# A change to a kernel

A Trainium2 kernel in raw Bass. Each change is traced through the code before it is run; then its result is given, and at the end why.

## The inputs

The reference program's inputs, by name, type and shape:

~~~text
x: float32 [4, 256, 256]
fside_BxSxS_0: float32 [4, 256, 256]
cond_512: float32 [4, 64]
L0_cond_w: float32 [256]
L0_cond_u: float32 [256]
L0_ffn_weight1: bfloat16 [704, 256]
L0_ffn_weight2: bfloat16 [704, 256]
L0_ffn_weight3: bfloat16 [256, 704]
L1_cond_w: float32 [256]
L1_cond_u: float32 [256]
L1_ffn_router_w: float32 [256, 8]
L1_ffn_gate_w: float32 [8, 256, 256]
L1_ffn_up_w: float32 [8, 256, 256]
L1_ffn_down_w: float32 [8, 256, 256]
L1_ffn_shared_gate_w: float32 [256, 256]
L1_ffn_shared_up_w: float32 [256, 256]
L1_ffn_shared_down_w: float32 [256, 256]
L2_cond_w: float32 [256]
L2_cond_u: float32 [256]
L2_ffn_w_gate: float32 [1024, 256]
L2_ffn_w_up: float32 [1024, 256]
L2_ffn_w_down: float32 [256, 1024]
L2_ffn_ln_weight: float32 [1024]
L3_cond_w: float32 [256]
L3_cond_u: float32 [256]
L3_ffn_ln1_w: float32 [256]
L3_ffn_ln2_w: float32 [256]
L3_ffn_wq: float32 [256, 2048]
L3_ffn_wk: float32 [256, 2048]
L3_ffn_wv: float32 [256, 2048]
L3_ffn_wo: float32 [2048, 256]
L3_ffn_gate_w: float32 [16, 256]
L3_ffn_eg_w: float32 [16, 176, 256]
L3_ffn_eu_w: float32 [16, 176, 256]
L3_ffn_ed_w: float32 [16, 256, 176]
L3_ffn_sg_w: float32 [352, 256]
L3_ffn_su_w: float32 [352, 256]
L3_ffn_sd_w: float32 [256, 352]
~~~

## The kernel

This version passes the check below. Parts that the changes do not touch are left out, as marked.

~~~python
from contextlib import ExitStack
import concourse.bass as bass
from concourse import mybir
F32 = mybir.dt.float32
F32R = mybir.dt.float32r
BF16 = mybir.dt.bfloat16
ALU = mybir.AluOpType
ACT = mybir.ActivationFunctionType
AX = mybir.AxisListType
P = 128
BATCH, SEQ, D = 4, 256, 256
T = BATCH * SEQ
KD = D // P
W = 512
NCH = KD * T // W
LAYERS = 4
# ... lines 17 to 23 left out
BLOCK, SUPER = 64, 32
FF0 = 704
ROWS12 = 2 * FF0 // P
NB = FF0 * D // BLOCK
NSB = NB // SUPER
COLS12 = ROWS12 * D
COLS3 = KD * FF0
F0_TILES = [(f * P, min(P, FF0 - f * P)) for f in range((FF0 + P - 1) // P)]
class Kit:
    def __init__(self, nc):
        self.nc, self.numbers = nc, []
    def numbered(self, name):
        self.numbers.append(self.nc.alloc_semaphore(name=name))
        return self.numbers[-1]
    def clear(self):
        self.nc.clear_and_free_semaphores(self.numbers)
def halves(ap):
    return ap.rearrange("p h t -> p (h t)")
def make_kept(nc, k, sb):
    k.X = sb("X", [P, KD, T], F32)
    k.XC = sb("XC", [P, KD, T], F32)
    k.ONES = sb("ONES", [P, P], F32)
    k.IDB = sb("IDB", [P, P], BF16)
    k.IDF = sb("IDF", [P, P], F32)
def make_gain(nc, k, sb, sem):
    k.V = sb("V", [P, KD, T], F32)
    k.VG = k.V
    k.EK = sb("EK", [P, KD, T], F32)
    k.EKV = sb("EKV", [P, KD, T], F32)
    k.EUK = {layer: sb(f"EUK{layer}", [P, KD, T], F32) for layer in (2, 3)}
    k.GAIN = sb("GAIN", [P, 2, KD, T], F32)
    k.DEC = sb("DEC", [P, LAYERS * KD * BATCH], F32)
# ... lines 56 to 61 stand in the diff
    k.g_w = sem("g_w")
    k.g_scan = sem("g_scan")
    k.g_sum = sem("g_sum")
    k.g_add = sem("g_add")
    k.g_rec = sem("g_rec")
    k.g_done = sem("g_done")
def chunk(t, j):
    return halves(t)[:, bass.ds(j * W, W)]
def gain_layer(c):
    return c // NCH, c % NCH
def gain_summed(c):
    return c // NCH == 0
# ... lines 74 to 80 stand in the diff
    layer, j = gain_layer(c)
    if c >= 2:
# ... lines 83 to 88 stand in the diff
    if c >= 1:
        pe.wait_ge(k.g_done, c)
    pe.wait_ge(k.g_scan, 8 * c + 4)
    pe.wait_ge(k.expo, 4 + layer)
    pe.matmul(den[:], k.IDF[:], k.DF[slot][:], start=True, stop=False)
    pe.matmul(den[:], k.IDF[:], k.DB[slot][:], start=False, stop=False)
    pe.matmul(den[:], k.IDF[:], chunk(k.EUK[layer][:], j), start=False, stop=True).then_inc(k.g_sum, 1)
    pe.wait_ge(k.g_scan, 8 * c + 8)
    pe.wait_ge(k.g_w, c + 1)
    pe.matmul(num[:], k.IDF[:], k.NF[slot][:], start=True, stop=False)
    pe.matmul(num[:], k.IDF[:], k.NB[slot][:], start=False, stop=False)
    pe.matmul(num[:], k.IDF[:], k.WV[:, c % 2], start=False, stop=True).then_inc(k.g_sum, 1)
class GainVector:
    def __init__(self, v, k, c):
# ... lines 103 to 110 stand in the diff
            at = self.j * W + s * SEQ
            dec = k.DEC[:, self.at + s:self.at + s + 1]
            v.tensor_tensor_scan(fw[:, s * SEQ:(s + 1) * SEQ], dec.to_broadcast([P, SEQ]),
                                 halves(of[:])[:, at:at + SEQ], 0.0, ALU.mult, ALU.add).then_inc(k.g_scan, 1)
            v.tensor_tensor_scan(bw[:, s * SEQ:(s + 1) * SEQ - 1][:, ::-1], halves(of[:])[:, at + 1:at + SEQ][:, ::-1],
                                 dec.to_broadcast([P, SEQ - 1]), 0.0, ALU.add, ALU.mult).then_inc(k.g_scan, 1)
    def den_scans(self):
        v, k, c = self.v, self.k, self.c
        if gain_free(c):
            v.wait_ge(k.g_done, gain_free(c))
        self.both_ways(k.EK, k.DF[self.slot], k.DB[self.slot])
# ... lines 122 to 144 stand in the diff
        if gain_summed(c):
            v.wait_ge(k.g_sum, 2 * gain_sum_no(c) + 2)
# ... lines 147 to 152 stand in the diff
        if s.res is not None:
            act.wait_ge(s.res, n + 1)
        if n >= 2:
            act.wait_ge(s.xc, n - 1)
        act.activation(s.SG[:, n % 2], chunk(k.X[:], j), ACT.Sigmoid).then_inc(s.sig, 1)
        if XH is not None and n >= 1:
            cond_high(act, k, s, XH, n - 1)
    if XH is not None:
        cond_high(act, k, s, XH, NCH - 1)
def cond_high(act, k, s, XH, n):
    act.wait_ge(s.xc, n + 1)
    act.activation(chunk(XH[:], ORDER[n]), chunk(k.XC[:], ORDER[n]), ACT.Copy).then_inc(s.xh, 1)
def cond_vector(v, k, s, par, acc=None, XH=None, XL=None):
    def residual(n):
        j = ORDER[n]
        v.tensor_tensor(chunk(k.X[:], j), chunk(k.X[:], j), acc[j][:], ALU.add).then_inc(s.res, 1)
    def low(n):
        v.wait_ge(s.xh, n + 1)
        v.tensor_tensor(chunk(XL[:], ORDER[n]), chunk(k.XC[:], ORDER[n]), chunk(XH[:], ORDER[n]).bitcast(F32),
                        ALU.subtract).then_inc(s.xl, 1)
    if acc is not None:
        residual(0)
        residual(1)
    for n, j in enumerate(ORDER):
        if acc is not None and n + 2 < NCH:
            residual(n + 2)
        v.wait_ge(s.sig, n + 1)
        v.tensor_tensor(chunk(k.XC[:], j), s.SG[:, n % 2], chunk(k.GAIN[:, par], j), ALU.mult).then_inc(s.xc, 1)
        if XL is not None and n >= 1:
            low(n - 1)
    if XL is not None:
        low(NCH - 1)
# ... lines 185 to 192 left out
def layer0(nc, k, io):
    b12, b3 = COLS12 // BLOCK, COLS3 // BLOCK
    NPAIR = 2 * len(F0_TILES)
# ... lines 196 to 198 left out
    with ExitStack() as ctx:
        def sb(name, shape, dt):
            return ctx.enter_context(nc.sbuf_tensor(name, shape, dt))
        def sem(name):
            return k.numbered(name)
        banks = k.banks
        half_banks = [b[:].bitcast(BF16) for b in banks]
        acc = [banks[4 + j] for j in range(NCH)]
        for layer in (0, 1):
            k.EUK[layer] = sb(f"EUK{layer}", [P, KD, T], F32)
        COND = sb("COND", [P, BATCH, 64], F32)
        WU = sb("WU", [P, LAYERS, 2, KD], F32)
# ... lines 211 to 213 left out
        ew = sb("ew", [P, LAYERS * KD], F32)
        base = sb("base", [P, LAYERS * KD], F32)
# ... lines 216 to 239 left out
        scal_d = nc.dram_tensor("block_max", (3 * NB,), BF16).ap()
        deq_d = nc.dram_tensor("block_scale", (3 * NB,), BF16).ap()
        cond = Cond("l0", sb, sem, residual=False)
        with nc.sbuf_tensor("STEP", [P, RING, COLS12], BF16) as STEP:
            pass
# ... lines 245 to 257 left out
        def _(sp):
# ... lines 259 to 262 left out
            sp.wait_ge(bmax, 2)
            sp.dma_start(scal_d[0:2 * NB].rearrange("(t p b) -> p t b", p=P, b=D // BLOCK),
                         blocks(bm[:, 0:b12], D // BLOCK)).then_inc(s_out, 16)
            sp.dma_start(scal_d[2 * NB:3 * NB].rearrange("(t p b) -> p t b", p=P, b=FF0 // BLOCK),
                         blocks(bm[:, b12:], FF0 // BLOCK)).then_inc(s_out, 16)
            sp.wait_ge(s_out, 32)
            sp.dma_start(q_s[:], scal_d.rearrange("(w p b) -> p w b", w=3, b=SUPER)).then_inc(s_in, 16)
            sp.wait_ge(qs, 12)
            sp.dma_start(deq_d.rearrange("(w p b) -> p w b", w=3, b=SUPER), q_d[:]).then_inc(d_out, 16)
            sp.wait_ge(d_out, 16)
            sp.dma_start(blocks(dq[:, 0:b12], D // BLOCK),
                         deq_d[0:2 * NB].rearrange("(t p b) -> p t b", p=P, b=D // BLOCK)).then_inc(d_in, 16)
            sp.dma_start(blocks(dq[:, b12:], FF0 // BLOCK),
                         deq_d[2 * NB:3 * NB].rearrange("(t p b) -> p t b", p=P, b=FF0 // BLOCK)).then_inc(d_in, 16)
        @block.gpsimd
        def _(pool):
            pool.memset(k.IDB[:], 0.0).then_inc(zeroed, 1)
            pool.memset(k.IDF[:], 0.0).then_inc(zeroed, 1)
            pool.wait_ge(zeroed, 2)
            for m in (k.IDB, k.IDF):
                pool.affine_select(out=m[:], in_=m[:], compare_op=ALU.not_equal, fill=1.0, base=0,
                                   pattern=[[-1, P]], channel_multiplier=1).then_inc(consts, 1)
            pool.memset(k.ONES[:], 1.0).then_inc(consts, 1)
            for t in (*k.NB, *k.DB):
                for s in range(2):
                    pool.memset(t[:, (s + 1) * SEQ - 1:(s + 1) * SEQ], 0.0).then_inc(consts, 1)
            pool.memset(WT12[:, :, ROWS12 * P:].bitcast(F32), 0.0).then_inc(consts, 1)
            pool.wait_ge(k.expo, 3)
            pool.wait_ge(k.g_vg, BATCH)
            for j in range(NCH):
# ... lines 293 to 298 stand in the diff
                          io["cond"].to_broadcast([P, BATCH * 64])).then_inc(ld_c, 16)
            act.dma_start(WU[:], io["wu"]).then_inc(ld_c, 16)
            act.wait_ge(factors, 1)
            act.activation(tf[:], tsum[:], ACT.Sigmoid).then_inc(small, 1)
            act.wait_ge(ld_c, 32)
            act.activation(ew[:].rearrange("p (l h) -> p l h", h=KD), WU[:, :, 0, :], ACT.Exp).then_inc(k.expo, 1)
            act.wait_ge(k.expo, 1)
            act.activation(base[:], ew[:], ACT.Exp, scale=-1.0).then_inc(k.expo, 1)
            act.wait_ge(capped, 1)
            act.activation(halves(k.EK[:]), halves(k.EK[:]), ACT.Exp).then_inc(k.expo, 1)
            act.wait_ge(factors, 3 + BATCH)
            act.wait_ge(capped, 1 + KD * LAYERS)
            for b in range(BATCH):
                t = slice(b * SEQ, (b + 1) * SEQ)
                act.activation(k.VG[:, :, t], k.V[:, :, t], ACT.Copy, scale=k.GF[:, b:b + 1]).then_inc(k.g_vg, 1)
            for l in range(LAYERS):
                act.wait_ge(capped, 1 + KD * (l + 1))
                act.activation(halves(k.EUK[l][:]), halves(k.EUK[l][:]), ACT.Exp).then_inc(k.expo, 1)
            for n, (b, at, cnt, h, t) in enumerate([(2, 0, 8, 0, 0), (3, 0, 3, 0, 8), (3, 3, 5, 1, 0), (4, 0, 6, 1, 5)]):
                act.wait_ge(turned, b - 1)
                act.activation(WT12[:, h, t * P:(t + cnt) * P], half_banks[b][:, at * P:(at + cnt) * P],
                               ACT.Copy).then_inc(wt, 1)
            act.wait_ge(turned, 4)
            act.activation(WT3[:, 0:4, :].rearrange("p f d -> p (f d)"), half_banks[5][:, 0:4 * D], ACT.Copy).then_inc(wt, 1)
            act.wait_ge(turned, 5)
            act.activation(WT3[:, 4, :], half_banks[7][:, 0:D], ACT.Copy).then_inc(wt, 1)
            act.activation(WT3[0:64, 5, :], half_banks[7][0:64, D:2 * D], ACT.Copy).then_inc(wt, 1)
            act.wait_ge(ld_x, 16)
            cond_scalar(act, k, cond, XH)
            def high(q):
# ... lines 329 to 333 left out
            for q in range(NPAIR):
# ... lines 335 to 341 left out
            high(NPAIR - 1)
        @block.vector
        def _(v):
            v.wait_ge(ld_c, 32)
            v.tensor_reduce(tsum[:], COND[:], AX.X, ALU.add).then_inc(factors, 1)
# ... lines 347 to 358 left out
            def caps(layers):
                for l in layers:
                    for h in range(KD):
                        v.tensor_scalar(k.EUK[l][:, h], k.V[:, h], WU[:, l, 1, h:h + 1], 30.0,
                                        ALU.add, ALU.min).then_inc(capped, 1)
            caps(range(LAYERS))
            v.wait_ge(small, 1)
            v.wait_ge(k.expo, 2)
            v.tensor_scalar(dfac[:], tf[:], 0.5, 0.5, ALU.mult, ALU.add).then_inc(factors, 1)
# ... lines 368 to 371 left out
            v.tensor_scalar(k.GF[:], tf[:], 0.2, 0.8, ALU.mult, ALU.add).then_inc(factors, 1)
            def scans(c):
                g = GainVector(v, k, c)
                g.den_scans()
                g.num_scans()
            def divide(c):
                GainVector(v, k, c).divide(banks[6][:], banks[7][:])
# ... lines 379 to 387 left out
            v.wait_ge(k.expo, 3)
# ... lines 389 to 391 left out
            divide(0)
            v.wait_ge(s_in, 16)
            v.tensor_reduce(q_sum[:], q_s[:], AX.X, ALU.add).then_inc(qs, 1)
            v.wait_ge(qmean, 1)
            v.tensor_scalar(q_mean[:], banks[6][:, 0:3], 1.0 / NB, None, ALU.mult).then_inc(qs, 1)
# ... lines 397 to 410 left out
            v.tensor_scalar(q_r[:], q_y[:], ROUND, ROUND, ALU.add, ALU.subtract).then_inc(qs, 1)
# ... lines 412 to 416 left out
            v.tensor_tensor(q_d[:], q_z[:], each(q_mean[0:NSB]), ALU.add).then_inc(qs, 1)
            scans(1)
            steps(0, COLS12, 0, 8, 11)
            divide(1)
            scans(2)
            steps(0, COLS12, 0, 11, NSTEP)
            divide(2)
            scans(3)
            v.tensor_tensor(blocks(SC[:, COLS12:], BLOCK), blocks(W3, BLOCK),
                            spread(rbm[:, b12:], BLOCK), ALU.mult).then_inc(scaled, 1)
            v.wait_ge(scaled, 3)
            def dequant(at, cols, where):
                for i, c in enumerate(range(0, cols, W)):
                    w = min(W, cols - c)
                    v.scalar_tensor_tensor(blocks(WQ[:, at + c:at + c + w], BLOCK),
                                           blocks(where[i][:, 0:w], BLOCK), NF4_VALUES[0],
                                           spread(dq[:, (at + c) // BLOCK:(at + c + w) // BLOCK], BLOCK),
                                           ALU.add, ALU.mult).then_inc(quant, 1)
            v.wait_ge(summed, NSTEP)
            v.wait_ge(d_in, 32)
            dequant(0, COLS12, banks[0:nb12])
            steps(COLS12, COLS3, NSTEP, 0, 5)
            divide(3)
            steps(COLS12, COLS3, NSTEP, 5, NSTEP)
            v.wait_ge(summed, 2 * NSTEP)
            dequant(COLS12, COLS3, [banks[5], banks[0], banks[1]])
            v.wait_ge(k.g_done, NCH)
            cond_vector(v, k, cond, 0, None, XH, XL)
            def low(q):
                size = F0_TILES[q // 2][1]
# ... lines 447 to 454 stand in the diff
                if q >= 2:
                    v.wait_ge(hlo, q - 1)
                v.tensor_tensor(H[0:size, q % 2], S[0:size, q % 2], banks[2 * (q % 2) + 1][0:size],
# ... lines 458 to 468 stand in the diff
            pe.wait_ge(consts, 12)
            def sum_steps(n, cols, where, i):
                pe.wait_ge(step, n + 1)
                for b, c in enumerate(range(0, cols, W)):
                    w = min(W, cols - c)
                    mm = pe.matmul(where[b][:, 0:w], k.IDB[:], STEP[:, n % RING, c:c + w],
                                   start=(i == 0), stop=(i == NSTEP - 1))
                mm.then_inc(summed, 1)
            for i in range(NSTEP):
                sum_steps(i, COLS12, banks, i)
                if i == 4:
                    gain_tensor(pe, k, 0, banks[6], banks[7])
                if i == 7:
                    pe.wait_ge(qs, 1)
                    pe.wait_ge(k.g_done, 1)
                    pe.matmul(banks[6][:, 0:3], k.ONES[0:NSB], q_sum[:], start=True, stop=True).then_inc(qmean, 1)
                    pe.wait_ge(qs, 2)
                    gain_tensor(pe, k, 1, banks[6], banks[7])
                if i == 10:
                    gain_tensor(pe, k, 2, banks[6], banks[7])
            gain_tensor(pe, k, 3, banks[6], banks[7])
            pe.wait_ge(quant, nb12)
            for i in range(NSTEP):
                sum_steps(NSTEP + i, COLS3, [banks[5], banks[0], banks[1]], i)
            for idx in range(KD * ROWS12):
                h, t = idx // ROWS12, idx % ROWS12
                mm = pe.transpose(half_banks[2 + idx // 8][:, (idx % 8) * P:(idx % 8 + 1) * P],
                                  WQ[:, t * D + h * P:t * D + (h + 1) * P], k.IDB[:])
                if idx % 8 == 7 or idx == KD * ROWS12 - 1:
                    mm.then_inc(turned, 1)
            pe.wait_ge(quant, nb12 + nb3)
            pe.wait_ge(k.g_done, NCH)
# ... lines 501 to 510 left out
                if q == 0:
                    pe.wait_ge(wt, 7)
                pe.wait_ge(cond.xl, 2 * (n + 1))
                if q >= 2:
                    pe.wait_ge(hmul, q - 1)
                for o in range(2):
                    for i, (h, part) in enumerate([(0, XH), (0, XL), (1, XH), (1, XL)]):
                        mm = pe.matmul(banks[2 * (q % 2) + o][:], WT12[:, h, o * FF0 + f0:o * FF0 + f0 + P],
                                       part[:, h, n * W:(n + 1) * W], start=(i == 0), stop=(i == 3))
                mm.then_inc(gate_up, 1)
            def down(q):
                f, n = q // 2, q % 2
                size = F0_TILES[f][1]
                pe.wait_ge(hhi, q + 1)
                pe.wait_ge(hlo, q + 1)
                for m in range(KD):
                    for part in (HH, HL):
                        mm = pe.matmul(acc[2 * m + n][:], WT3[0:size, f, m * P:(m + 1) * P], part[0:size, q % 4],
                                       start=(f == 0 and part is HH), stop=(f == len(F0_TILES) - 1 and part is HL))
                mm.then_inc(down0, 1)
            for q in range(NPAIR + 2):
                if q < NPAIR:
                    up(q)
                if q >= 2:
                    down(q - 2)
LAG = 2
E1 = 8
F1 = 256
WCOLS1 = 3 * KD * F1
UP1, DOWN1 = KD * F1, 2 * KD * F1
# ... lines 541 to 551 stand in the diff
    return PIECES1[STEPS1 + left * j // TILES1:STEPS1 + left * (j + 1) // TILES1]
def layer1(nc, k, io):
    NT = T // P
    with ExitStack() as ctx:
        def sb(name, shape, dt):
            return ctx.enter_context(nc.sbuf_tensor(name, shape, dt))
        def sem(name):
            return k.numbered(name)
        banks = k.banks
        acc = [banks[4 + j] for j in range(NCH)]
        WS = sb("WS1", [P, WCOLS1], F32)
        WE = sb("WE1", [P, E1 * WCOLS1], F32)
        RW = sb("RW1", [P, KD, E1], F32)
        PRIO = sb("PRIO1", [P, E1], F32)
        TILE = sb("TILE1", [P, TILES1, E1], F32)
        BEFORE = sb("BEFORE1", [P, P], BF16)
        ALL = sb("ALL1", [P, P], BF16)
        ONE8 = sb("ONE81", [P, E1], F32)
        ZERO = sb("ZERO1", [P, D], F32)
        top = sb("top1", [P, NT], F32)
        EQ = sb("EQ1", [P, NT, E1], F32)
        KEY = sb("KEY1", [P, NT, E1], F32)
        kmax = sb("kmax1", [P, NT], F32)
        HOT = sb("HOT1", [P, NT, E1], BF16)
        score = sb("score1", [P, NT], F32)
        need = sb("need1", [P, E1], F32)
        tiles = sb("tiles1", [P, E1], F32)
        ends = sb("ends1", [P, E1], F32)
        begin = sb("begin1", [P, E1], F32)
        AT = sb("AT1", [P, NT, E1], F32)
# ... lines 582 to 624 left out
            def load(j):
                if j >= RING1:
                    sp.wait_ge(xt_turned, j - RING1 + 1)
                sp.dma_start(XIN[:, j % RING1], xs_d[j * P:(j + 1) * P]).then_inc(x_in[j % RING1], 16)
            sp.wait_ge(scat, 16 * NT)
            for j in range(RING1):
                load(j)
            for j in range(TILES1):
                if j + RING1 < TILES1:
                    load(j + RING1)
                sp.wait_ge(y, j + 1)
                sp.dma_start(ys_d[j * P:(j + 1) * P], YO[:, j % RING1]).then_inc(y_out[j % RING1], 16)
        @block.gpsimd
        def _(pool):
            pool.memset(ZERO[:], 0.0).then_inc(made, 1)
            for e in range(E1):
                pool.memset(PRIO[:, e:e + 1], float(E1 - e)).then_inc(consts, 1)
            pool.memset(ONE8[:], 1.0).then_inc(consts, 1)
            pool.memset(ALL[:], 1.0).then_inc(consts, 1)
            pool.memset(BEFORE[:], 1.0).then_inc(made, 1)
            pool.wait_ge(made, 2)
            pool.affine_select(out=BEFORE[:], in_=BEFORE[:], compare_op=ALU.is_ge, fill=0.0, base=-1,
                               pattern=[[1, P]], channel_multiplier=-1).then_inc(consts, 1)
            for j in range(TILES1):
                pool.memset(TILE[:, j], float(j)).then_inc(consts, 1)
            for c in range(FIRST_GAIN1, FIRST_GAIN1 + 2):
                gain_pool(pool, k, c)
            pool.wait_ge(zeroed, 16)
            pool.wait_ge(pos, 10)
            for t in range(NT):
# ... lines 655 to 662 stand in the diff
                pool.indirect_dma_start(YG[:, t], None, ys_d, bass.IndirectOffsetOnAxis(ap=SLOT[:, t:t + 1], axis=0)
                                        ).then_inc(y_in[t], 16)
        @block.scalar
        def _(act):
            cond_scalar(act, k, cond)
            act.wait_ge(rt, 1)
            act.activation(score[:], top[:], ACT.Sigmoid).then_inc(sc, 1)
            act.wait_ge(sc, 1)
            act.wait_ge(turned, 1)
            for t in range(NT):
                act.activation(XTOK[:, t], banks[t // 2][:, (t % 2) * D:(t % 2 + 1) * D], ACT.Copy,
                               scale=score[:, t:t + 1]).then_inc(xtok, 1)
            for q in range(4):
                act.wait_ge(s_up, q + 1)
                if q >= 2:
                    act.wait_ge(s_h, q - 1)
                act.activation(SS[:, q % 2], shared_banks[q % 2][0][:], ACT.Silu).then_inc(s_silu, 1)
            def turn(j):
                act.wait_ge(xt_turned, j + 1)
                if j >= 2:
                    act.wait_ge(up, j - 1)
                act.activation(XT[:, j % 2], banks[2][:, 0:KD * P], ACT.Copy).then_inc(xt, 1)
            def product(j):
                act.wait_ge(h_turned, j + 1)
                if j >= 2:
                    act.wait_ge(down, j - 1)
                act.activation(HF[:, j % 2], banks[3][:, 0:F1], ACT.Copy).then_inc(hf, 1)
            def result(j):
                act.wait_ge(down, j + 1)
                if j >= RING1:
# ... lines 693 to 710 left out
        def _(v):
            cond_vector(v, k, cond, 1, acc)
            v.wait_ge(logits, 1)
            v.tensor_reduce(top[:], lg, AX.X, ALU.max).then_inc(rt, 1)
            v.wait_ge(rt, 1)
            v.tensor_tensor(EQ[:], lg, each(top[:]), ALU.is_equal).then_inc(rt, 1)
            v.wait_ge(rt, 2)
            v.wait_ge(consts, E1 + 3 + TILES1)
            v.tensor_tensor(KEY[:], EQ[:], over_tokens(PRIO[:]), ALU.mult).then_inc(rt, 1)
            v.wait_ge(rt, 3)
            v.tensor_reduce(kmax[:], KEY[:], AX.X, ALU.max).then_inc(rt, 1)
            v.wait_ge(rt, 4)
            v.tensor_tensor(HOT[:], KEY[:], each(kmax[:]), ALU.is_equal).then_inc(rt, 1)
            v.wait_ge(hot_sum, 1)
            v.tensor_scalar(need[:], total, 63.5, 1.0 / P, ALU.add, ALU.mult).then_inc(pos, 1)
            v.wait_ge(pos, 1)
            v.tensor_scalar(tiles[:], need[:], ROUND, ROUND, ALU.add, ALU.subtract).then_inc(pos, 1)
            v.wait_ge(pos, 2)
            v.tensor_tensor_scan(ends[:], ONE8[:], tiles[:], 0.0, ALU.mult, ALU.add).then_inc(pos, 1)
            v.wait_ge(pos, 3)
            v.tensor_tensor(begin[:], ends[:], tiles[:], ALU.subtract).then_inc(pos, 1)
            v.tensor_tensor(PAST[:], ends[:].rearrange("p (o e) -> p o e", o=1).to_broadcast([P, TILES1, E1]), TILE[:],
                            ALU.is_le).then_inc(pos, 1)
            v.wait_ge(pos, 4)
            v.scalar_tensor_tensor(AT[:], over_tokens(begin[:]), float(P), rank, ALU.mult, ALU.add).then_inc(pos, 1)
            v.wait_ge(pos, 5)
            v.tensor_reduce(which[:], PAST[:], AX.X, ALU.add).then_inc(pos, 1)
            v.wait_ge(pos, 6)
            v.tensor_tensor(AT[:], AT[:], HOT[:], ALU.mult).then_inc(pos, 1)
            v.wait_ge(pos, 8)
            v.tensor_reduce(place[:], AT[:], AX.X, ALU.add).then_inc(pos, 1)
# ... lines 742 to 768 stand in the diff
            pe.wait_ge(r_in, 16)
            for t in range(NT):
                for i in range(KD):
                    mm = pe.matmul(lg[:, t], k.XC[:, i, t * P:(t + 1) * P], RW[:, i], start=(i == 0), stop=(i == KD - 1))
            mm.then_inc(logits, 1)
            for t in range(NT):
                for i in range(KD):
                    mm = pe.transpose(banks[t // 2][:, (t % 2) * D + i * P:(t % 2) * D + (i + 1) * P],
                                      k.XC[:, i, t * P:(t + 1) * P], k.IDF[:])
            mm.then_inc(turned, 1)
            def shared_up(q):
                f, n = q // 2, q % 2
                for o in range(2):
                    for i in range(KD):
                        at = o * UP1 + i * F1 + f * P
                        mm = pe.matmul(shared_banks[q % 2][o][:], WS[:, at:at + P], k.XC[:, i, n * W:(n + 1) * W],
                                       start=(i == 0), stop=(i == KD - 1))
                mm.then_inc(s_up, 1)
            pe.wait_ge(ws_in, 16)
            shared_up(0)
            pe.wait_ge(rt, 5)
            pe.wait_ge(consts, E1 + 3)
            pe.matmul(rank[:], BEFORE[:], HOT[:], start=True, stop=False, skip_group_check=True)
            for t in range(NT - 1):
                after = HOT[:, t:t + 1].to_broadcast([P, NT - 1 - t, E1])
                pe.matmul(rank[:, t + 1:], ALL[:], after, start=False, stop=(t == NT - 2), skip_group_check=True)
            for t in range(NT):
                mm = pe.matmul(total, ALL[:], HOT[:, t], start=(t == 0), stop=(t == NT - 1), skip_group_check=True)
            mm.then_inc(hot_sum, 1)
# ... lines 798 to 855 left out
            for m in range(KD):
                for n in range(2):
                    if m == 0:
                        pe.wait_ge(y, TILES1 - (TILES1 - 1 - n) % 2)
                    else:
                        pe.wait_ge(k.g_done, LAYERS * NCH)
# ... lines 862 to 873 left out
def layer2(nc, k, io):
    NT = T // P
    with ExitStack() as ctx:
        def sb(name, shape, dt):
            return ctx.enter_context(nc.sbuf_tensor(name, shape, dt))
        def sem(name):
            return k.numbered(name)
# ... lines 881 to 924 left out
        def _(pool):
            pool.wait_ge(wsc, 2)
            pool.tensor_scalar(RAW[:, 2], RAW[:, 2], SW[:, 2:3], ROUND, ALU.mult, ALU.add).then_inc(dround, 1)
# ... lines 928 to 982 left out
        def _(v):
            cond_vector(v, k, cond, 0, [banks[4 + j] for j in range(NCH)])
# ... lines 985 to 995 left out
            for t in range(NT):
                v.tensor_scalar(Q32[:, t], banks[t // 2][:, (t % 2) * D:(t % 2 + 1) * D], SX[:, t:t + 1], ROUND,
                                ALU.mult, ALU.add).then_inc(q32, 1)
# ... lines 999 to 1007 left out
            for m in range(2):
                v.tensor_scalar(RAW[:, m], RAW[:, m], SW[:, m:m + 1], ROUND, ALU.mult, ALU.add).then_inc(wsc, 1)
# ... lines 1010 to 1025 left out
            v.tensor_scalar(ms[:], ss[:], 1.0 / FF2, 1e-6, ALU.mult, ALU.add).then_inc(post, 1)
# ... lines 1027 to 1044 left out
            for t in range(NT):
                v.tensor_scalar(H[:, t], H[:, t], s2[:, t:t + 1], ROUND, ALU.mult, ALU.add).then_inc(hr, 1)
# ... lines 1047 to 1053 left out
        def _(pe):
            pe.wait_ge(cond.xc, NCH)
# ... lines 1056 to 1111 left out
GROUPS = HEADS // 2
GCOL = 512
EPS3 = 1e-6
class Norm:
# ... lines 1116 to 1126 left out
    def scalar(self, act, k):
        act.wait_ge(self.mean, 1)
        act.activation(self.rt[:], self.ms[:], ACT.Sqrt).then_inc(self.root, 1)
        for n in range(NCH):
            act.wait_ge(self.xn, n + 1)
            j = ORDER[n]
            act.activation(chunk(self.XH[:], j), chunk(self.HN[:], j), ACT.Copy).then_inc(self.xh, 1)
    def vector(self, v, k, LN):
        v.wait_ge(self.sums, 1)
        v.tensor_scalar(self.ms[:], k.banks[0][:, 0:T // P], 1.0 / D, EPS3, ALU.mult, ALU.add).then_inc(self.mean, 1)
        v.wait_ge(self.root, 1)
        v.reciprocal(self.rstd[:], self.rt[:]).then_inc(self.rec, 1)
        for n in range(NCH):
            j = ORDER[n]
            v.wait_ge(self.spread, n // 2 + 1)
            v.scalar_tensor_tensor(chunk(self.HN[:], j), chunk(k.XC[:], j), LN[:, self.col, j // 2:j // 2 + 1],
# ... lines 1143 to 1145 left out
        self.low(v, NCH - 1)
    def low(self, v, n):
        v.wait_ge(self.xh, n + 1)
        j = ORDER[n]
        v.tensor_tensor(chunk(self.XL[:], j), chunk(self.HN[:], j), chunk(self.XH[:], j).bitcast(F32),
# ... lines 1151 to 1172 left out
def steps_of(g):
    last = isinstance(g, int) and g == GROUPS - 1
    for step in PLAN:
        kind, n = step[0], int(step[1:])
        if kind == "D":
            if not last:
                yield "C", n, g + 1
        else:
            yield kind, n, g
def layer3_cond(nc, k):
    with ExitStack() as ctx:
# ... lines 1184 to 1191 left out
        def _(v):
            cond_vector(v, k, cond, 1, [k.banks[4 + j] for j in range(NCH)])
def layer3_attention(nc, k, io):
    scale = float(HD) ** -0.5
    with ExitStack() as ctx:
        def sb(name, shape, dt):
            return ctx.enter_context(nc.sbuf_tensor(name, shape, dt))
        def sem(name):
            return ctx.enter_context(nc.semaphore(name))
# ... lines 1201 to 1232 left out
        def evacuate(eng, g, c, do):
            eng.wait_ge(proj, 12 * g + c + 1)
            if later(g):
                if c < 4:
                    eng.wait_ge(scores, 8 * (g - 1) + 4)
                elif c < 8:
# ... lines 1239 to 1251 left out
        def split_low(pool, g, slot):
            for m in range(4):
                pool.wait_ge(w_high, 4 * g + (m + 1))
                c = slice(m * GCOL, (m + 1) * GCOL)
                pool.tensor_tensor(WL[:, slot, c], RAW[:, slot, c], WH[:, slot, c].bitcast(F32),
# ... lines 1257 to 1268 left out
        def split_high(act, g, count, slot, m):
            act.wait_ge(raw_in[slot], 16 * count)
# ... lines 1271 to 1273 left out
            act.activation(WH[:, slot, c], RAW[:, slot, c], ACT.Copy).then_inc(w_high, 1)
# ... lines 1275 to 1313 left out
        def _(v):
# ... lines 1315 to 1320 left out
            def body(g, u, r):
                for kind, n, to in steps_of(g):
# ... lines 1323 to 1327 left out
                    if kind == "S":
# ... lines 1329 to 1331 left out
                        for i, (a, b) in enumerate(((0, P), (P, 3 * P))):
                            v.tensor_tensor_reduce(EX[:, s, a:b], banks[2 + s][:, a:b], MASK[:, 2 * P - (b - a):],
                                                   1.0, NEG, ALU.add, ALU.max,
# ... lines 1335 to 1351 left out
                    if kind == "W":
                        v.wait_ge(wo, 4 * g + n + 1)
                        v.tensor_tensor(chunk(k.XC[:], n), chunk(k.XC[:], n), banks[n % 2][:], ALU.add).then_inc(added, 1)
# ... lines 1355 to 1358 left out
        def _(pe):
            norm.tensor(pe, k)
            def project(g, slot, n):
                s = n % 2
                if n == 0:
                    pe.wait_ge(w_low, 4 * (g + 1))
                    if not later(g):
                        pe.wait_ge(norm.xl, NCH)
                if n in (4, 5) and later(g):
                    pe.wait_ge(added, 4 * g - 5 + n)
                elif n >= 2 or later(g):
                    pe.wait_ge(evac[s], 6 * g + n // 2)
                if 4 <= n < 8:
                    for t in (2 * (n - 4), 2 * (n - 4) + 1):
                        passes = [(h, x, w) for h in range(KD) for x, w in ((XH, WH), (XL, WH), (XH, WL))]
                        for i, (h, x, w) in enumerate(passes):
                            at = 2 * GCOL + h * 2 * HD
                            mm = pe.matmul(banks[s][:, (t % 2) * 2 * HD:(t % 2 + 1) * 2 * HD],
                                           x[:, h, t * P:(t + 1) * P], w[:, slot, at:at + 2 * HD],
                                           start=(i == 0), stop=(i == len(passes) - 1))
                else:
# ... lines 1380 to 1382 left out
                    for i, (h, x, w) in enumerate(passes):
                        at = (c2 // 2) * GCOL + (h * 2 + head) * HD
                        mm = pe.matmul(banks[s][:], w[:, slot, at:at + HD], x[:, h, half * W:(half + 1) * W],
                                       start=(i == 0), stop=(i == len(passes) - 1))
                mm.then_inc(proj, 1)
            def output(slot, n, heads):
                m, half = n // 2, n % 2
                for head in heads:
                    for i, (w, x) in enumerate(((WH, AH), (WH, AL), (WL, AH))):
                        at = 3 * GCOL + head * D + m * P
                        mm = pe.matmul(banks[n % 2][:], w[:, slot, at:at + P], x[:, head, half * W:(half + 1) * W],
                                       start=(head == 0 and i == 0), stop=(head == 1 and i == 2))
                return mm
            def body(g, u, r):
                slot = 0 if u is None else (1 + u) % 2
                last = isinstance(g, int) and g == GROUPS - 1
                for kind, n, to in steps_of(g):
# ... lines 1400 to 1402 left out
                    if kind == "C":
                        project(to, slot if n >= 4 else 1 - slot, n)
# ... lines 1405 to 1432 left out
                    if kind == "P":
                        pe.wait_ge(al, 8 * g + 4)
                        pe.wait_ge(evac[s], 6 * g + (6 if last else 8))
                        output(slot, n, (0,))
                    if kind == "W":
# ... lines 1438 to 1441 left out
                        output(slot, n, (1,) if n < 2 else (0, 1)).then_inc(wo, 1)
# ... lines 1443 to 1455 left out
def pieces(c):
    at, end = c * P, min((c + 1) * P, TAILS3)
    while at < end:
        which, lo = divmod(at, TAIL3)
        n = min(TAIL3 - lo, end - at)
        yield at - c * P, n, which // 2, which % 2, lo
# ... lines 1462 to 1468 left out
class Packed:
    TWS = 3
    def __init__(self, nc, k, sb, sem, weights, routed_d, XH, XL):
# ... lines 1472 to 1488 left out
        for i in range(UNITS3):
            n = 2 if i < PAIRS3 else 2 * sum(len(list(pieces(2 * (i - PAIRS3) + f))) for f in range(len(chunks_of(i))))
            raw[i % 2] += 16 * n
            self.raw_count[i] = raw[i % 2]
        for w in range(1, SETS3):
            tw[w % self.TWS] += 16 * (2 if w < PAIRS3 else len(list(pieces(w - PAIRS3))))
            self.tw_count[w] = tw[w % self.TWS]
    def load_raw(self, sp, i):
        slot = i % 2
        if i >= 2:
            sp.wait_ge(self.w_low, 3 * (i - 1))
        up = self.RAW[:, slot, 0:2 * GC3].rearrange("p (o r) -> p o r", r=2 * P)
        if i < PAIRS3:
            sp.dma_start(up, self.weights[i][:, 0:4 * 3 * P].rearrange("p (o r) -> p o r", r=3 * P)[:, :, 0:2 * P]
                         ).then_inc(self.raw_in[slot], 16)
            sp.dma_start(self.RAW[:, slot, 2 * GC3:], self.weights[i][:, 12 * P:12 * P + 2 * D]).then_inc(
                self.raw_in[slot], 16)
            return
        for f in range(len(chunks_of(i))):
            for at, n, pair, which, lo in pieces(2 * (i - PAIRS3) + f):
                r = 2 * P + which * HEAD3 + lo
                sp.dma_start(up[:, :, f * P + at:f * P + at + n],
                             self.weights[pair][:, 0:4 * 3 * P].rearrange("p (o r) -> p o r", r=3 * P)[:, :, r:r + n]
                             ).then_inc(self.raw_in[slot], 16)
                r = which * HEAD3 + lo
                sp.dma_start(self.RAW[at:at + n, slot, 2 * GC3 + f * D:2 * GC3 + (f + 1) * D],
                             self.weights[pair][r:r + n, 12 * P + 2 * D:]).then_inc(self.raw_in[slot], 16)
    def load_tw(self, sp, w):
        slot = w % self.TWS
# ... lines 1518 to 1521 left out
        else:
            parts = [(at, n, pair, which) for at, n, pair, which, lo in pieces(w - PAIRS3)]
        for at, n, pair, which in parts:
            row = 2 * (pair - 1) + which if pair else EXPERTS3
            sp.dma_start(self.TW[at:at + n, slot], self.routed_d[row:row + 1].to_broadcast([n, T])).then_inc(
                self.tw_in[slot], 16)
# ... lines 1528 to 1637 left out
def layer3_experts(nc, k, io):
    NT = T // P
    with ExitStack() as ctx:
        def sb(name, shape, dt):
            return ctx.enter_context(nc.sbuf_tensor(name, shape, dt))
        def sem(name):
            return ctx.enter_context(nc.semaphore(name))
# ... lines 1645 to 1697 left out
        def _(v):
# ... lines 1699 to 1706 left out
            v.tensor_reduce(tot[:], PR[:], AX.X, ALU.add).then_inc(rt, 1)
# ... lines 1708 to 1722 left out
            v.tensor_reduce(tot[:], CW[:], AX.X, ALU.add).then_inc(rt, 1)
# ... lines 1724 to 1729 left out
        def _(pe):
            norm.tensor(pe, k)
            pe.wait_ge(norm.xl, NCH)
# ... lines 1733 to 1749 left out
def store(nc, k, io):
    with ExitStack() as ctx:
# ... lines 1752 to 1756 left out
        def _(v):
            for n, j in enumerate(ORDER):
                v.tensor_tensor(chunk(k.XC[:], j), chunk(k.XC[:], j), k.banks[4 + j][:], ALU.add).then_inc(owned, 1)
                v.wait_ge(owned, n + 1)
                v.tensor_tensor(chunk(k.X[:], j), chunk(k.X[:], j), chunk(k.XC[:], j), ALU.add).then_inc(added, 1)
        @block.sync
        def _(sp):
            for n, j in enumerate(ORDER):
                sp.wait_ge(added, n + 1)
                sp.dma_start(io["out"][:, j * W:(j + 1) * W], chunk(k.X[:], j)).then_inc(sent, 16)
            sp.wait_ge(sent, 16 * NCH)
# ... lines 1768 to 1782 left out
def kernel(**inputs):
# ... lines 1784 to 1796 left out
    host = {
# ... lines 1798 to 1800 left out
        "wu": np.stack([np.stack([vector(a[f"L{l}_cond_{n}"]) for n in "wu"], 1) for l in range(LAYERS)], 1),
# ... lines 1802 to 1804 left out
    host["l1_experts"] = np.stack([
        np.concatenate([flat(rows(g)), flat(rows(u)), flat(rows(d))], 1)
        for g, u, d in [(a["L1_ffn_shared_gate_w"], a["L1_ffn_shared_up_w"], a["L1_ffn_shared_down_w"])]
        + list(zip(a["L1_ffn_gate_w"], a["L1_ffn_up_w"], a["L1_ffn_down_w"]))])
# ... lines 1809 to 1842 left out
~~~

## The check

Each version is built for the chip and then run in the instruction-level simulator with its race detector on. The run must end, and the outputs must be finite and agree with the reference within bounds. A version can fail by a data race, a semaphore race, a deadlock, NaN or inf, wrong values, a read of memory that it has not written, or a refusal by the build. The simulator fills memory that was never written with NaN and refuses most reads of bytes that still belong to an earlier tile.

## Change 1, to the kernel above

~~~diff
--- before.py
+++ after.py
@@ -56,6 +56,8 @@
     k.GF = sb("GF", [P, BATCH], F32)
     k.WV = sb("WV", [P, 2, W], F32)
     k.NF, k.NB, k.DF, k.DB = [[sb(f"{n}{i}", [P, W], F32) for i in range(2)] for n in ("NF", "NB", "DF", "DB")]
+    k.g_both = sem("g_both")
+    k.g_all = sem("g_all")
     k.expo = sem("expo")
     k.g_vg = sem("g_vg")
     k.g_ekv = sem("g_ekv")
@@ -74,7 +76,7 @@
 def gain_sum_no(c):
     return sum(gain_summed(i) for i in range(c))
 def gain_slot(c):
-    return c % 2 if gain_summed(c) else 0
+    return c % 2
 def gain_free(c):
     return max([i + 1 for i in range(c) if gain_slot(i) == gain_slot(c)], default=0)
 def gain_pool(pool, k, c):
@@ -83,6 +85,17 @@
         pool.wait_ge(k.g_done, c - 1)
     pool.wait_ge(k.expo, 4 + layer)
     pool.tensor_tensor(k.WV[:, c % 2], chunk(k.EUK[layer][:], j), chunk(k.VG[:], j), ALU.mult).then_inc(k.g_w, 1)
+def gain_queue(pool, k, c):
+    layer, j = gain_layer(c)
+    slot = gain_slot(c)
+    n = c - gain_sum_no(c)
+    pool.wait_ge(k.g_scan, 8 * c + 8)
+    pool.dma_start(k.DF[slot][:], k.DB[slot][:], accum_op=ALU.add).then_inc(k.g_both, 16)
+    pool.dma_start(k.NF[slot][:], k.NB[slot][:], accum_op=ALU.add).then_inc(k.g_both, 16)
+    pool.wait_ge(k.g_both, 32 * n + 32)
+    pool.wait_ge(k.g_w, c + 1)
+    pool.dma_start(k.DF[slot][:], chunk(k.EUK[layer][:], j), accum_op=ALU.add).then_inc(k.g_all, 16)
+    pool.dma_start(k.NF[slot][:], k.WV[:, c % 2], accum_op=ALU.add).then_inc(k.g_all, 16)
 def gain_tensor(pe, k, c, den, num):
     layer, j = gain_layer(c)
     slot = gain_slot(c)
@@ -103,8 +116,6 @@
         self.v, self.k, self.c, self.slot = v, k, c, gain_slot(c)
         self.layer, self.j = gain_layer(c)
         self.at = 2 * c
-    def piece(self, n):
-        (self.den_scans, self.num_scans, self.add, self.divide)[n]()
     def both_ways(self, of, fw, bw):
         v, k = self.v, self.k
         for s in range(2):
@@ -122,23 +133,11 @@
     def num_scans(self):
         self.v.wait_ge(self.k.g_ekv, self.j + 1)
         self.both_ways(self.k.EKV, self.k.NF[self.slot], self.k.NB[self.slot])
-    def add(self):
-        v, k, c, s = self.v, self.k, self.c, self.slot
-        n = 4 * (c - gain_sum_no(c))
-        v.wait_ge(k.g_scan, 8 * c + 8)
-        v.tensor_tensor(k.DF[s][:], k.DF[s][:], k.DB[s][:], ALU.add).then_inc(k.g_add, 1)
-        v.tensor_tensor(k.NF[s][:], k.NF[s][:], k.NB[s][:], ALU.add).then_inc(k.g_add, 1)
-        v.wait_ge(k.expo, 4 + self.layer)
-        v.wait_ge(k.g_add, n + 1)
-        v.tensor_tensor(k.DF[s][:], k.DF[s][:], chunk(k.EUK[self.layer][:], self.j), ALU.add).then_inc(k.g_add, 1)
-        v.wait_ge(k.g_w, c + 1)
-        v.wait_ge(k.g_add, n + 2)
-        v.tensor_tensor(k.NF[s][:], k.NF[s][:], k.WV[:, c % 2], ALU.add).then_inc(k.g_add, 1)
     def divide(self, den=None, num=None):
         v, k, c, s = self.v, self.k, self.c, self.slot
         if den is None:
             den, num = k.DF[s][:], k.NF[s][:]
-            v.wait_ge(k.g_add, 4 * (c - gain_sum_no(c)) + 4)
+            v.wait_ge(k.g_all, 32 * (c - gain_sum_no(c) + 1))
         else:
             v.wait_ge(k.g_sum, 2 * gain_sum_no(c) + 1)
         v.reciprocal(k.DF[s][:], den).then_inc(k.g_rec, 1)
@@ -147,6 +146,21 @@
         v.wait_ge(k.g_rec, c + 1)
         v.scalar_tensor_tensor(chunk(k.GAIN[:, self.layer % 2], self.j), k.DF[s][:], 1e8, num,
                                ALU.min, ALU.mult).then_inc(k.g_done, 1)
+def gain_pieces(first, last):
+    for c in range(first, last + 1):
+        if c < last:
+            yield c, "den"
+            yield c, "num"
+        if c > first:
+            yield c - 1, "divide"
+def gain_piece(v, k, c, what):
+    g = GainVector(v, k, c)
+    if what == "den":
+        g.den_scans()
+    elif what == "num":
+        g.num_scans()
+    else:
+        g.divide()
 ORDER = [0, 2, 1, 3]
 def cond_scalar(act, k, s, XH=None):
     for n, j in enumerate(ORDER):
@@ -293,6 +307,8 @@
                 pool.tensor_tensor(chunk(k.EKV[:], j), chunk(k.EK[:], j), chunk(k.VG[:], j), ALU.mult).then_inc(k.g_ekv, 1)
             for c in range(2 * NCH):
                 gain_pool(pool, k, c)
+                if not gain_summed(c):
+                    gain_queue(pool, k, c)
         @block.scalar
         def _(act):
             act.dma_start(COND[:].rearrange("p b c -> p (b c)"),
@@ -447,8 +463,7 @@
                 v.wait_ge(hhi, q + 1)
                 v.tensor_tensor(HL[0:size, q % 4], H[0:size, q % 2], HH[0:size, q % 4].bitcast(F32),
                                 ALU.subtract).then_inc(hlo, 1)
-            def gain_piece(n):
-                GainVector(v, k, NCH + n // 4).piece(n % 4)
+            pieces = list(gain_pieces(NCH, 2 * NCH))
             for q in range(NPAIR):
                 size = F0_TILES[q // 2][1]
                 v.wait_ge(silu0, q + 1)
@@ -458,11 +473,7 @@
                                 ALU.mult).then_inc(hmul, 1)
                 if q >= 1:
                     low(q - 1)
-                if q < 4 * NCH - NPAIR:
-                    gain_piece(2 * q)
-                    gain_piece(2 * q + 1)
-                else:
-                    gain_piece(q + 4 * NCH - NPAIR)
+                gain_piece(v, k, *pieces[q])
             low(NPAIR - 1)
         @block.tensor
         def _(pe):
@@ -541,11 +552,7 @@
 TILES1 = (T + E1 * (P - 1)) // P
 RING1 = 3
 FIRST_GAIN1 = 2 * NCH
-def gain_pieces():
-    for c in range(FIRST_GAIN1, LAYERS * NCH):
-        for what in ("den", "num", "add", "divide"):
-            yield c, what
-PIECES1 = list(gain_pieces())
+PIECES1 = list(gain_pieces(FIRST_GAIN1, LAYERS * NCH))
 STEPS1 = 4
 def pieces_after(j):
     left = len(PIECES1) - STEPS1
@@ -655,8 +662,10 @@
                 pool.wait_ge(xtok, t + 1)
                 pool.indirect_dma_start(xs_d, bass.IndirectOffsetOnAxis(ap=SLOT[:, t:t + 1], axis=0), XTOK[:, t],
                                         None).then_inc(scat, 16)
-            for c in range(FIRST_GAIN1 + 2, LAYERS * NCH):
-                gain_pool(pool, k, c)
+            for c in range(FIRST_GAIN1, LAYERS * NCH):
+                if c >= FIRST_GAIN1 + 2:
+                    gain_pool(pool, k, c)
+                gain_queue(pool, k, c)
             for n in range(RING1):
                 pool.wait_ge(y_out[n], 16 * len(range(n, TILES1, RING1)))
             for t in range(NT):
@@ -742,27 +751,17 @@
             v.wait_ge(pos, 9)
             v.tensor_copy(SLOT[:], place[:]).then_inc(pos, 1)
             v.tensor_scalar(EID[:], which[:], float(E1 - 1), float(WCOLS1), ALU.min, ALU.mult).then_inc(pos, 1)
-            def piece(c, what):
-                g = GainVector(v, k, c)
-                if what == "den":
-                    g.den_scans()
-                elif what == "num":
-                    g.num_scans()
-                elif what == "add":
-                    g.add()
-                else:
-                    g.divide()
             for q in range(STEPS1):
                 v.wait_ge(s_silu, q + 1)
                 v.tensor_tensor(HS[:, q], SS[:, q % 2], shared_banks[q % 2][1][:], ALU.mult).then_inc(s_h, 1)
-                piece(*PIECES1[q])
+                gain_piece(v, k, *PIECES1[q])
             for j in range(TILES1):
                 v.wait_ge(silu, j + 1)
                 if j >= 2:
                     v.wait_ge(h_turned, j - 1)
                 v.tensor_tensor(HT[:, j % 2], ST[:, j % 2], banks[j % 2][:, F1:2 * F1], ALU.mult).then_inc(h, 1)
                 for c, what in pieces_after(j):
-                    piece(c, what)
+                    gain_piece(v, k, c, what)
         @block.tensor
         def _(pe):
             pe.wait_ge(cond.xc, NCH)
~~~

### Trace

1. Hunks in order.
   - `make_gain` adds the semaphores `g_both` and `g_all`.
   - `gain_slot` becomes `c % 2` for every chunk, which touches DF/DB/NF/NB.
   - `gain_queue` is new: four accumulating DMAs per unsummed chunk on the Pool queue, over DF, DB, NF, NB, EUK and WV.
   - `piece` and `add` go, and with them the waits on `g_add`. `divide` now waits on `g_all`.
   - `gain_piece` becomes a module function and `gain_pieces` takes `first` and `last`, with divide(c-1) placed after the scans of c.
   - The layer 0 Pool loop calls `gain_queue` for c = 4..7, and the layer 0 Vector loop runs one piece per q.
   - `PIECES1` is rebuilt for c = 8..15.
   - The layer 1 Pool loop covers 8..15, with `gain_pool` only from 10.
   - The local `piece` is replaced by `gain_piece`.

2. Slots. Chunks 0..3 are summed and already used c % 2. Chunk 4 takes slot 0, so `gain_free(4)` is 3. Chunk 5 takes slot 1, value 4. Chunk 6 takes slot 0, value 5. Chunk 15 takes slot 1, value 14. `den_scans` waits on `g_done` with these values, and each divide that satisfies them stands earlier in the Vector stream. `num_scans` follows on the same engine, so NF/NB are covered too.

3. Layer 0 piece count. `gain_pieces(4, 8)` yields den4, num4, den5, num5, div4, den6, num6, div5, den7, num7, div6, div7. That is 12. F0_TILES has 6 entries, so NPAIR = 12 and `pieces[q]` is in range at q = 11.

4. Layer 1 piece count. Eight chunks give 24 pieces. The first four are den8, num8, den9, num9. TILES1 = (1024 + 1016) // 128 = 15. For j = 0 the slice is 4..5, which is div8. For j = 7 it is 4 + 9 to 4 + 10, one piece. For j = 14 it ends at 24. All are emitted.

5. Legality of the DMAs. Both sides are SBUF, F32 and [128, 512]. The Trainium skill (DMA: Bandwidth & Descriptors) ties accumulate during DMA to the GpSimd-issued path, and these are issued from `pool`. There is no cast and no PSUM operand. The destination names each element once.

6. Can the first pair read unfinished scans? `pool.wait_ge(k.g_scan, 8 * c + 8)` covers all eight scans of chunk c: 40 at c = 4, 128 at c = 15. The backward scans leave the last column of each SEQ span alone. Those columns come from Pool memsets that increment `consts`, and the Pool itself never waits on that count. The tensor stream waits `consts` 12 (2 + 1 + 8 + 1) before its matmuls. `g_sum` then reaches the layer 0 divides, and those precede den4 in the Vector stream. The path through `g_scan` therefore orders the memsets before the DMA.

7. Is the second accumulation on the same destination ordered after the first? Chunk 4 has n = 0: the two `g_both` DMAs total 32 and the Pool waits 32. Chunk 5 has n = 1, wait 64. Before chunk 5's pair is issued, chunk 4's full 32 has been seen, so no later increment can stand in for a missing one. `g_both` is sound, and DF/NF are complete before EUK or WV is added. `g_w` c + 1 covers WV, and `gain_pool`'s earlier wait on `expo` covers EUK.

8. WV reuse. `gain_pool(6)` rewrites slot 0 after `g_done` 5, hence after divide 4. The divide waits on `g_all`, so this reuse is covered if that wait is sound.

9. Deadlock. In layer 0, `gain_queue(4)` needs 40 scans, met after q = 1. `gain_pool(5)` needs `g_done` 4, given by divide(3). `gain_queue(5)` needs 48, met after q = 3. Divide 4 at q = 4 needs only `g_all` 32. `gain_pool(6)` needs `g_done` 5 and then proceeds. In layer 1 the scatters precede `gain_queue(8)` and depend on `xtok` and `pos`, not on div8. `gain_pool(10)` needs `g_done` 9 from div8 at tile 0. No printed cycle appears.

10. Can `g_all` be met by the wrong increments? Chunk 4 issues two DMAs of 16 each, and the Pool never waits for them. Divide 4 waits `g_all >= 32`. The Vector stream issues den5 and num5 before divide 4, so `g_scan` 48 can arrive while chunk 4's last pair is pending. `gain_pool(5)` asks for `g_done` 4, already true. `gain_queue(5)` issues and awaits its `g_both` pair, then issues `k.DF[1]` and `k.NF[1]` with `.then_inc(k.g_all, 16)`. No wait between chunk 4's `g_all` pair and chunk 5's names `g_all` or divide 4. Four DMAs may increment one semaphore while a wait for 32 is open.

11. Does chunk 5's awaited `g_both` order them? On the chip perhaps. The skill says the Pool path posts +1 from all 16 engines, and that a semaphore increment lands after every earlier write of its engine. All 32 increments of chunk 5's `g_both` would then imply chunk 4's landed data. That is a property of the engines, not a semaphore edge. The same page advises one semaphore per in-flight slot and says an earlier DMA's data is not ordered by sharing a queue. A checker that orders DMAs only by their own completion counts sees no edge. The unchanged code always splits such streams: `x_in[j % RING1]`, `y_out[j % RING1]`, `y_in[t]`, `raw_in[slot]`.

12. Layer 1 repeats it more tightly. After the scatters `g_scan` is typically at 80, because den9 and num9 stand in the first four pieces. `gain_queue(8)` issues its `g_all` pair (target 32·5 = 160) and `gain_queue(9)` follows with no intervening wait on divide 8. Later, chunk 10's `gain_pool` waits `g_done` 9, yet chunk 9's pair may still be open when chunk 10's is issued, since num10 precedes divide 9.

13. Numerics. The sums are the same fp32 additions in the same order: forward + backward, then + EUK or WV. No wrong value is expected if completions arrive in order. Two extra semaphores and no new SBUF buffer leave space unchanged.

14. Weighing. Counts, slots, indices and legality close. The one open place is `g_all`: increments of chunk c + 1 are not ordered by any wait against divide(c)'s wait, first at chunks 4 and 5. The forecast is a semaphore race reported there. If the checker credits in-order completion on the Pool queue, the version passes. A data race on DF between the late accumulate and `reciprocal` is the same fault in another form.

Verdict before the run: it fails with a semaphore race (chance of passing: 36 in 100).

### Result

The version passed the check. It also gave the right result on a Trainium2 chip.

## Why change 1 passed

A near version deadlocked:

~~~text
DeadlockException: Deadlock detected!
simulate(): machine quiescent with 16 timeline(s) still parked — deadlock:
  Core 0: PL waits for DVE, DVE waits for PL.
  Core 0: PL is stuck at I-110 (EventSemaphore, just before kernel.py:87): g_done (Sem110) is 4 and must be >= 5. DVE I-456 (TensorScalarPtr, kernel.py:151) would add 1, but comes 1 instruction after I-454, where DVE is stuck; 11 more instructions would add to it.
  Core 0: DVE is stuck at I-454 (Reciprocal, kernel.py:147): g_all (Sem101) is 0 and must be >= 32. PL I-1152 (DMACopy, kernel.py:97) would add 16, but comes 61 instructions after I-110, where PL is stuck; 15 more instructions would add to it.
[cut]
~~~

From that version to this one (the hunks that bear on the fault; 8 others are left out):

~~~diff
--- before.py
+++ after.py
@@ -297,4 +308,6 @@
             for c in range(2 * NCH):
                 gain_pool(pool, k, c)
+                if not gain_summed(c):
+                    gain_queue(pool, k, c)
         @block.scalar
         def _(act):
~~~

The easiest place to break is the order of Pool's stream in layer 0. `gain_pool(6)` waits for `g_done` 5, which divide 4 gives. Divide 4 waits for `g_all` 32, and the first 32 come from `gain_queue(4)`. So `gain_queue(4)` must stand before `gain_pool(6)` on Pool. The lines `if not gain_summed(c):` and `gain_queue(pool, k, c)`, inside the `2 * NCH` loop, put it there.

The near version lacks those two lines. Its message shows Pool stuck at I-110 with `g_done` 4 of 5. DVE is stuck at I-454, the reciprocal, with `g_all` 0 of 32. The DMACopy I-1152 that would add 16 comes 61 instructions after I-110. The deciding rule, from the message and the code, is that an engine parked on a wait never reaches its own later instructions.

The shared `g_all` also holds. Chunk 5's `g_all` pair is issued only after `pool.wait_ge(k.g_both, 32 * n + 32)`, here 64. The DMA page of the Trainium skill says that all 16 engines post on the Pool path, and that each increment lands after every earlier write of its engine. Chunk 4's last pair has then landed. That the race detector credits the same order is likely, since it raised nothing. The chip run gave the right result.

The trace in hindsight. Steps 10 to 12 led to the wrong forecast. Step 10 says that no wait between the two `g_all` pairs "names `g_all` or divide 4". That is true, but `pool.wait_ge(k.g_both, 32 * n + 32)` stands between them. Step 11 derived that chunk 5's full `g_both` implies chunk 4's landed data. It then set this aside by assuming, unchecked, a checker that "orders DMAs only by their own completion counts". The separate semaphores of other streams, such as `x_in[j % RING1]`, do not show that sharing fails here.

Step 12 repeats the error. `gain_queue(9)` waits for `g_both` 192 and `gain_queue(10)` for 224 before their `g_all` pairs, which closes both cases by the same skill-page rule.

Step 9 traced the Pool and Vector order correctly and closed the deadlock. It did not say that the result rests on `gain_queue(4)` standing ahead of `gain_pool(6)`. The counts in steps 2 to 8 recount correctly.

To carry over. When sums move to DMAs queued on Pool, check that each queued group stands in Pool's stream before any Pool wait that depends on its result. Where successive groups on the Pool queue share a semaphore, look for a full-count wait on later DMAs of that queue, which post on all 16 engines, before calling it a race.
